# A change to a kernel

A Trainium2 kernel in Tile. Each change is traced through the code before it is run; then its result is given, and at the end why.

## The inputs

The reference program's inputs, by name, type and shape:

~~~text
x: float32 [8, 8, 256, 256]
L0_conv_fc0_w: float32 [4, 10, 4]
L0_conv_fc0_b: float32 [40]
L0_conv_w_w: float32 [4, 4, 10, 10]
L0_conv_w_b: float32 [4, 40]
L0_conv_sp_w1: float32 [4, 4, 10, 10, 12, 12, 2]
L0_conv_sp_w2: float32 [4, 4, 10, 10, 12, 12, 2]
L0_conv_betas: float32 [4, 4]
L0_conv_fc1_w: float32 [4, 128, 10]
L0_conv_fc1_b: float32 [512]
L0_conv_fc2_w: float32 [4, 2, 128]
L0_conv_fc2_b: float32 [8]
~~~

## The kernel

This version passes the check below. Parts that the changes do not touch are left out, as marked.

~~~python
from contextlib import ExitStack
import numpy as np
import concourse.bass as bass
import concourse.tile as tile
from concourse import mybir
from concourse.masks import make_identity
from concourse._compat import with_exitstack
F32 = mybir.dt.float32
I32 = mybir.dt.int32
AF = mybir.ActivationFunctionType
ALU = mybir.AluOpType
AX = mybir.AxisListType
PSUM = bass.MemoryType.PSUM
NB = 8
C = 8
HW = 256
NPIX = HW * HW
G = 4
WID = 10
NM = 12
HID = 128
EPS = 1e-5
PAD = -2.0
BIG = 3.0e38
NBLK = 3
NCH = 11
NQ = 4
NO = 3
CS = 2 * NCH
PIX = 2 * HW
DR = 2
STEPS = 128
BEHIND = mybir.DependencyInfo(mybir.DependencyClass.Sync, mybir.DependencyReason.DATA)
REST = ("ff", "f", "f", "fC", "fc"), ("f", "fc", "ffC", "ff", "fc")
@with_exitstack
def fno_dilate_kernel(ctx: ExitStack, tc: tile.TileContext, a: dict, out: bass.AP):
    nc = tc.nc
    mm = nc.tensor.matmul
    PE, DVE = mybir.EngineType.PE, mybir.EngineType.DVE
    ACT, SP = mybir.EngineType.Activation, mybir.EngineType.SP
    const = ctx.enter_context(tc.tile_pool(name="const", bufs=1))
    sb = ctx.enter_context(tc.tile_pool(name="sb", bufs=2))
    ps = ctx.enter_context(tc.tile_pool(name="ps", bufs=2, space=PSUM))
    dram = ctx.enter_context(tc.tile_pool(name="dram", bufs=2, space=bass.MemoryType.DRAM))
    def ps_a(name):
        return ps.tile([128, 512], F32, tag="one", bufs=2, name=name)
    def ps_tri(name):
        return ps.tile([128, 3, 512], F32, tag="tri", bufs=2, name=name)
    def ps_four(name):
        one, tri = ps_a(f"{name}_0"), ps_tri(f"{name}_1")
        return one, tri, [one] + [tri[:, i, :] for i in range(3)]
    def part(i):
        return slice(32 * i, 32 * i + 32)
    n_img = a["x"].shape[0]
    turned = const.tile([128, 3, 2048], F32, tag="turned", name="turned")
    def load_x(b):
        for i in range(2):
            nc.sync.dma_start(turned[:, i], a["xw"][b, :, i])
    def load(name, shape, eng=nc.gpsimd):
        t = const.tile(list(shape), F32, tag=f"c_{name}", name=f"c_{name}")
        eng.dma_start(t, a[name])
        return t
    load_x(0)
    beta_p = load("beta_p", (128, 4))
    beta_a = const.tile([128, 4 * G], F32, tag="c_beta_a", name="c_beta_a")
    nc.gpsimd.dma_start(beta_a, a["beta"].partition_broadcast(128))
    ident = const.tile([128, 128], F32, tag="ident", name="ident")
    make_identity(nc, ident)
    grp = load("grp", (128, 128), nc.sync)
    fw = load("fw", (128, 2, 32), nc.sync)
    fw8 = load("fw8", (128, 8, 32), nc.sync)
    stack = load("stack", (128, 32), nc.sync)
    fc0x = load("fc0x", (128, 6))
    fc0c = load("fc0c", (128, 2, 32))
    wbd = load("wbd", (128, 4 * NO, G))
    wt = load("wt", (128, 4, G, 32))
    er = load("er", (128, 2, 32), nc.sync)
    unf = load("unf", (128, 3, 32), nc.sync)
    avg = const.tile([128, 128], F32, tag="avg", name="avg")
    nc.vector.memset(avg, 1.0 / 128)
    xe = load("xe", (128, 6, G, 5), nc.sync)
    wext = const.tile([128, G, WID, 5], F32, tag="c_wext", name="c_wext")
    nc.sync.dma_start(wext.rearrange("p g o j -> p (g o j)"), a["wext"].partition_broadcast(128))
    cz = load("cz", (128, 5, NO, G))
    fold = load("fold", (128, 3, 32))
    rowg = load("rowg", (128, NBLK, NQ, CS))
    binv = load("binv", (128, HW))
    eb = load("eb", (128, NBLK, 32))
    bias3 = load("bias3", (128, 1))
    w1 = load("w1", (128, NBLK, HID))
    w2 = load("w2", (128, G, 47))
    b2 = load("b2", (128, 1))
    edge = load("edge", (128, 4))
    h = const.tile([128, NCH, NQ, PIX], F32, tag="h", name="h")
    yin = const.tile([128, DR + 2, HW + 2], F32, tag="yin", name="yin")
    nc.vector.memset(yin, -BIG)
    y_rows = [dram.tile([C * HW + 2, HW], F32, tag=f"y{i}", bufs=1, name=f"y_rows{i}") for i in range(2)]
    for t in y_rows:
        for r in (0, C * HW + 1):
            nc.gpsimd.dma_start(t[r : r + 1], yin[0:1, 0, :HW])
    zt = const.tile([128, CS, NQ, 32], F32, tag="zt", name="zt")
    nc.vector.memset(zt[:, :, :, NBLK * WID :], 0.0)
    fz = const.tile([128, NO, G, 32], F32, tag="fz", name="fz")
    nc.vector.memset(fz, 0.0)
    fs = const.tile([128, 4, 3, 3, NO, G], F32, tag="fs", name="fs")
    nc.vector.memset(fs, 0.0)
    dc = const.tile([128, 32], F32, tag="dc", name="dc")
    nc.vector.memset(dc, 0.0)
    def softplus(t, n, name):
        e = const.tile([128, n], F32, tag=f"{name}_e", name=f"{name}_e")
        nc.vector.tensor_scalar(e, t, -1.0, None, ALU.mult)
        nc.vector.tensor_tensor(e, e, t, ALU.max)
        nc.scalar.activation(e, e, AF.Exp, scale=-1.0)
        nc.vector.tensor_scalar(e, e, 1.0, None, ALU.add)
        nc.scalar.activation(e, e, AF.Ln)
        sp = const.tile([128, n], F32, tag=f"{name}_sp", name=f"{name}_sp")
        nc.vector.tensor_scalar(sp, t, 0.0, None, ALU.max)
        nc.vector.tensor_tensor(sp, sp, e, ALU.add)
        nc.vector.tensor_scalar(sp, sp, 1e-20, None, ALU.max)
        rs = const.tile([128, n], F32, tag=f"{name}_rs", name=f"{name}_rs")
        nc.vector.tensor_scalar(rs, sp, 1.1, None, ALU.mult)
        nc.vector.reciprocal(rs, rs)
        return sp, rs
    sp_p, rs_p = softplus(beta_p, 4, "bp")
    sp_a, rs_a = softplus(beta_a, 4 * G, "ba")
    io = const.tile([128, 4 * G], F32, tag="io", name="io")
    nc.vector.tensor_copy(io[:, 0:4], sp_a[:, 0:4])
    nc.vector.tensor_tensor(io[:, 4:12], sp_a[:, 4:12], rs_a[:, 0:8], ALU.mult)
    nc.vector.tensor_copy(io[:, 12:16], rs_a[:, 8:12])
    nc.vector.tensor_scalar(w1, w1, sp_p[:, 3:4], None, ALU.mult)
    for g in range(G):
        nc.vector.tensor_scalar(w2[:, g, :], w2[:, g, :], rs_a[:, 12 + g : 13 + g], None, ALU.mult)
    wc = const.tile([128, 32], F32, tag="wc", name="wc")
    p = ps_tri("p_wc")
    for g in range(G):
        mm(p[32 * g : 32 * g + 6, 0, :32], fc0x[part(g), :], wt[part(g), 0, g, :], start=True, stop=True)
    for i in range(2):
        for r in range(4):
            mm(p[part(r), 1, NO * G * i : NO * G * (i + 1)], fc0c[:, i, :], wbd[:, NO * r : NO * (r + 1), :],
               start=True, stop=True)
    nc.vector.memset(wc, 0.0)
    for g in range(G):
        gs = slice(32 * g, 32 * g + 6)
        nc.vector.tensor_scalar(wc[gs, :], p[gs, 0, :32], sp_p[gs, 0:1], None, ALU.mult)
    wm = wbd
    nc.vector.memset(wm, 0.0)
    for g in range(G):
        nc.vector.tensor_scalar(wm[32 * g : 32 * g + 2, :WID, g], wc[32 * g : 32 * g + 2, :WID], -1.0, None, ALU.mult)
    cv = const.tile([128, 2, NO, G], F32, tag="cv", name="cv")
    nc.vector.tensor_tensor(
        cv.rearrange("p i o g -> p (i o) g"), p[:, 1, : 2 * NO * G].rearrange("p (i g) -> p i g", g=G),
        sp_a[:, 0:4].unsqueeze(1).to_broadcast([128, 2 * NO, G]), ALU.mult,
    )
    for l in range(3):
        nc.vector.tensor_tensor(
            cz[:, l], cz[:, l], sp_a[:, 4 * l : 4 * l + 4].unsqueeze(1).to_broadcast([128, NO, G]), ALU.mult,
        )
    nc.vector.tensor_tensor(cz[:, 0], cz[:, 0], cv[:, 0], ALU.add)
    nc.vector.tensor_copy(cz[:, 4], cv[:, 1])
    nc.vector.tensor_tensor(
        wt, wt, io.rearrange("p (l g) -> p l g", l=4).unsqueeze(3).to_broadcast([128, 4, G, 32]), ALU.mult,
    )
    nc.vector.tensor_tensor(
        wext.rearrange("p g o j -> p g (o j)"), wext.rearrange("p g o j -> p g (o j)"),
        io[:, 0:4].unsqueeze(2).to_broadcast([128, G, 5 * WID]), ALU.mult,
    )
    alone = [True]
    def copy_banks(pairs, by_act):
        done = []
        for i, (dst, src) in enumerate(pairs):
            if i in by_act:
                ins = nc.scalar.activation(dst, src, AF.Identity).ins
            else:
                ins = nc.vector.tensor_copy(dst, src).ins
            for other in done:
                if other.engine != ins.engine:
                    tc.declare_no_dep(ins, other, reason="two engines read banks of one tile and write apart")
            done.append(ins)
    def stats_end(st, name, out_):
        mv = sb.tile([128, 2], F32, tag="mv", name=f"mv_{name}")
# ... lines 181 to 183 left out
        p = ps_tri(f"p_st_{name}")[:, 0, :]
        mm(p[:, 0:1], grp, mv[:, 0:1], start=True, stop=True)
        mr = sb.tile([128, 2], F32, tag="mr", bufs=4, name=f"mr_{name}")
        nc.vector.tensor_copy(mr[:, 0:1], p[:, 0:1])
        d = sb.tile([128, 1], F32, tag="d", name=f"d_{name}")
        nc.vector.tensor_tensor(d, mv[:, 0:1], mr[:, 0:1], ALU.subtract)
        nc.vector.scalar_tensor_tensor(mv[:, 1:2], d, d, mv[:, 1:2], ALU.mult, ALU.add)
        yield
        yield
        q = ps_tri(f"p_sv_{name}")[:, 0, :]
        mm(q[:, 0:1], grp, mv[:, 1:2], start=True, stop=True)
        v, r = mv[:, 0:1], mr[:, 1:2]
        nc.vector.tensor_scalar(v, q[:, 0:1], EPS, None, ALU.add)
# ... lines 197 to 199 left out
    def rsqrt(v, r, d):
        nc.vector.tensor_scalar(r.bitcast(I32), v.bitcast(I32), -0.5, float(0x5F3759DF), ALU.mult, ALU.add)
        nc.vector.tensor_scalar(v, v, -0.5, None, ALU.mult)
        for _ in range(4):
            nc.vector.tensor_tensor(d, r, r, ALU.mult)
            nc.vector.tensor_tensor(d, d, v, ALU.mult)
            nc.vector.scalar_tensor_tensor(r, d, 1.5, r, ALU.add, ALU.mult)
    def group_means(p, v):
        mm(p[:, 0:G], avg, v, start=True, stop=True)
        for g in range(G):
            mm(p[part(g), G : G + 1], avg[:, 0:32], v[:, g : g + 1], start=True, stop=True)
    def spectrum_x(b, out_):
        x = turned[:, 0:2].rearrange("p i (g f) -> p i g f", g=G)
        st = sb.tile([128, G, 2, 6], F32, tag="bn", bufs=1, name=f"bn_x{b}")
# ... lines 214 to 217 left out
        mv = sb.tile([128, G, 2], F32, tag="mvx", name=f"mv_x{b}")
# ... lines 219 to 225 left out
        mr = sb.tile([128, 2, G + 1], F32, tag="mrx", name=f"mr_x{b}")
        d = sb.tile([128, 2, G + 1], F32, tag="dx", bufs=1, name=f"d_x{b}")
# ... lines 228 to 270 left out
        cols = a3.rearrange("p g (j k) -> p g j k", j=2)
# ... lines 272 to 285 left out
        bt = sb.tile([128, 2, 3, G, WID], F32, tag="B", bufs=1, name=f"B_{b}_0")
# ... lines 287 to 297 left out
        yield
    def spectrum_table(k, term):
        return 0 if k == term else (1 if k == 0 else 2)
    def windows(g):
        v = zt[:, 0:16, g, : NBLK * WID].rearrange("p r i -> p i r")
        (pp, pn), (i0, i1), (r0, r1) = [tuple(x) for x in v.ap]
        return bass.AP(v.tensor, v.offset, [[pp, pn], [i0, i1], [(CS - 16) * r0, 2], [r0, r1]])
    def spectrum_h(b, l, out_):
        rows = turned.rearrange("p t f -> p (t f)")[:, : NBLK * WID * 128]
        view = rows.rearrange("p (g i k) -> p i g k", g=G, k=32)
        for g in range(G):
            nc.vector.transpose(
                rows[:, 960 * g : 960 * (g + 1)].rearrange("p (i r) -> p i r", r=32), windows(g))
            yield "f" if g % 2 else "fc"
        yield "fc"
        p = ps_a(f"p_b_{b}_{l}")
        for term in range(2):
            for blk in range(NBLK):
                for q in range(4):
                    k0 = 12 * term + 3 * q
                    mm(p[part(q), 120 * term : 120 * term + 120], eb[:, blk, :],
                       view[:, WID * blk : WID * (blk + 1), :, k0 : k0 + 3], start=blk == 0, stop=blk == NBLK - 1)
        half = turned[:, 2, 0:360].rearrange("p (t k g i) -> p t k g i", t=3, k=3, g=G)
        s = io[:, 4 * l : 4 * l + 4].unsqueeze(1).unsqueeze(3).to_broadcast([128, 3, G, WID])
        src = [p[:, 120 * t : 120 * t + 120].rearrange("p (i g k) -> p k g i", i=WID, g=G) for t in range(2)]
        for t in range(2):
            nc.vector.tensor_tensor(half[:, t], src[t], s, ALU.mult)
        nc.vector.tensor_scalar(half[:, 2], half[:, 0], -1.0, None, ALU.mult)
        yield "f"
        for i in range(2):
            for q in range(4):
                mm(p[part(q), 240:480], unf[part(q), i, :],
                   half[part(q), i : i + 2].rearrange("p t k g i -> p (t k g i)"), start=i == 0, stop=i == 1)
        bt = sb.tile([128, 2, 3, G, WID], F32, tag="B", bufs=1, name=f"B_{b}_{l}")
        nc.vector.tensor_copy(bt.rearrange("p t k g i -> p (t k g i)"), p[:, 240:480])
        out_["bt"] = bt
    def load_sw(l, k):
        t = sb.tile([128, G, 2 * WID, WID], F32, tag="sw", bufs=3)
        nc.sync.dma_start(t.rearrange("p g m i -> p (g m i)"), a["spw"][l, k])
        return t
    def mix(b, l, out_):
        s = [sb.tile([128, 3, 2, WID, G], F32, tag=f"S{i}", bufs=1, name=f"S{i}_{b}_{l}") for i in range(2)]
        bt, sw = out_["bt"], out_["sw"]
        for n in range(12):
            k, k2 = n // 4, n // 2 % 2
            pr = turned[:, 2, 1024 * k2 : 1024 * k2 + 800].rearrange("p (g m i) -> p g m i", g=G, i=WID)
            if n % 2 == 0:
                nc.vector.tensor_tensor(
                    pr, sw[k], bt[:, k2, k].unsqueeze(2).to_broadcast([128, G, 2 * WID, WID]), ALU.mult)
            else:
                nc.vector.tensor_reduce(
                    s[k2][:, k].rearrange("p s o g -> p (s o) g"),
                    pr.rearrange("p g m i -> p m g i"), AX.X, ALU.add,
                )
            if l == 0:
                if n % 2 or n > 7:
                    yield
            elif n not in (0, 2, 6, 10):
                yield {1: "fc", 4: "fC", 7: "fC", 9: "fC"}.get(n, "f")
            if n == 2 and l == 3 and b + 1 < n_img:
                load_x(b + 1)
        for i, (x, y, op) in enumerate((
                (s[0][:, :, 0], s[1][:, :, 1], ALU.subtract), (s[0][:, :, 1], s[1][:, :, 0], ALU.add),
                (s[1][:, :, 1], s[0][:, :, 0], ALU.subtract))):
            three = [t[:, :, :9].rearrange("p k (r o) g -> p k r (o g)", r=3) for t in (x, y)]
            nc.vector.tensor_tensor(fs[:, 0:3, i].rearrange("p r k o g -> p k r (o g)"), *three, op)
            nc.vector.tensor_tensor(fs[:, 3, i, :, 0], x[:, :, 9], y[:, :, 9], op)
        yield "fc"
        n_f = 6 * NO * G
        if l > 0:
            nc.vector.tensor_copy(fz[:, :, :, 24], cz[:, l])
        if l < 2:
            nc.vector.tensor_copy(fz[:, :, :, 25], cz[:, 4 if l == 0 else 3])
        one, tri, banks = ps_four(f"p_f_{b}_{l}")
        for term in range(2):
            for r in range(4):
                for q in range(4):
                    mm(banks[q][part(r), :n_f], fold[part(q), term, :],
                       fs[part(q), r, term : term + 2].rearrange("p t k o g -> p (t k o g)"),
                       start=term == 0, stop=term == 1)
        if l == 0:
            mr = out_["mr"]
            nc.vector.tensor_tensor(dc[:, 0:1], mr[:, 0:1], mr[:, 1:2], ALU.mult)
            out_["wcn"] = sb.tile([128, 32], F32, tag="wcn", bufs=1, name=f"wcn_{b}")
            nc.vector.tensor_scalar(out_["wcn"], wc, mr[:, 1:2], None, ALU.mult)
            for r in range(4):
                mm(one[part(r), n_f : n_f + NO * G], dc, wm[:, NO * r : NO * (r + 1), :], start=True, stop=True)
        cols = fz.rearrange("p o g c -> p (o g) c")
        nc.vector.tensor_copy(
            cols[:, :, 6:24].rearrange("p x (q c) -> p q c x", q=3),
            tri[:, :, :n_f].rearrange("p q (c x) -> p q c x", c=6))
        nc.vector.tensor_copy(
            cols[:, :, 0:6].rearrange("p x c -> p c x"), one[:, :n_f].rearrange("p (c x) -> p c x", c=6))
        if l == 0:
            nc.vector.tensor_tensor(
                fz[:, :, :, 24], one[:, n_f : n_f + NO * G].rearrange("p (o g) -> p o g", o=NO), cz[:, 0], ALU.add)
    def rows_of(b, l, side):
        zv = zt[:, :, :, : NBLK * WID].rearrange("p r f (n o) -> p o n r f", n=NBLK)
        if l % 2:
            hold()
        yield "ffc"
        for oi in range(NO):
            name = f"p_g_{b}_{l}_{oi}"
            if oi == 0:
                one, tri, banks = ps_four(name)
            else:
                tri = ps_tri(name)
                banks = [tri[:, r, :] for r in range(3)]
            if l % 2 == 0:
                for r, p in enumerate(banks):
                    mm(p[:, : NBLK * CS * NQ], fz[part(r), oi].rearrange("p g k -> p (g k)"),
                       rowg[part(r)].rearrange("p n j r -> p (n j r)"), start=True, stop=True)
            else:
                for g in range(G):
                    for j in range(NQ):
                        for r, p in enumerate(banks):
                            last = mm(p[part(j), NBLK * CS * g : NBLK * CS * (g + 1)], fz[part(r), oi, g, :],
                               rowg[part(r), :, j, :], start=True, stop=True)
            n = NBLK * CS * NQ
            pairs = []
            for r in (1, 2, 3, 0) if oi == 0 else (0, 1, 2):
                src = banks[r][:, :n]
                if l % 2 == 0:
                    dst = zv[:, NO * r + oi].rearrange("p n r f -> p n f r")
                    src = src.rearrange("p (n f r) -> p n f r", n=NBLK, r=CS)
                else:
                    dst = zv[:, NO * r + oi].rearrange("p n r f -> p f n r")
                    src = src.rearrange("p (f n r) -> p f n r", f=NQ, n=NBLK)
                pairs.append((dst, src))
            by_act = (1, 3) if alone[0] or l % 2 and oi == 0 else ()
            copy_banks(pairs, by_act if oi < 2 else (0, 2))
            yield "fcf"[oi]
            if l == 3 and oi != 1:
                next(side, None)
        if l % 2:
            hold(last)
        if l < 3:
            yield "t"
    def read_x(b, c):
        if b < n_img:
            for g in range(G):
                nc.sync.dma_start(h[32 * g : 32 * g + 6, c].rearrange("p f w -> p (f w)"), a["xp"][b, c, g])
    def layer(b, l, out_, stored, side, ahead):
        group_in_f = l % 2 == 1
        def turn(c, halves=(0, 1)):
            dst = turned[:, c % 3].rearrange("p (s f x) -> p f s x", s=2, f=NQ)
            for i in halves:
                nc.vector.transpose(
                    dst[:, 2 * i : 2 * i + 2], h[:, c, 2 * i : 2 * i + 2].rearrange("p f (s x) -> p f s x", s=2))
        def chunks_of(k):
            return sorted(range(2 * k, min(2 * k + 2, NCH)), key=lambda c: c % 3)
        def transform(k):
            cs = chunks_of(k)
            n, lo = len(cs), cs[0] % 3
            step = cs[-1] % 3 - lo if n == 2 else 1
            t = turned[:, lo : lo + step * (n - 1) + 1 : step].rearrange("p n (r v i) -> p n r v i", r=2 * NQ, v=8)
            one, tri, banks = ps_four(f"p_d_{b}_{l}_{k}")
            for v in range(8):
                for q in range(NQ):
                    mm(banks[q][part(v % 4), : 240 * n], fw8[part(q), v, :],
                       t[part(q), :, :, v, : NBLK * WID], start=v < 4, stop=v >= 4)
            e = turned[:, (2 * k + 1) % 3, : 960 * n].rearrange("p (q x) -> p q x", q=NQ)
            nc.vector.tensor_copy(e[:, 0], one[:, : 240 * n])
            nc.scalar.activation(e[:, 1:4], tri[:, :, : 240 * n], AF.Identity)
        def gather(k):
            cs = chunks_of(k)
            n = len(cs)
            e = turned[:, (2 * k + 1) % 3, : 960 * n].rearrange("p (q r f i) -> p q r f i", q=NQ, r=2 * n, f=NQ)
            p = ps_a(f"p_u_{b}_{l}_{k}")
            for g in range(NQ):
                m = e[:, :, :, g].rearrange("p q r i -> p r q i") if group_in_f else e[:, g]
                mm(p[part(g), : 240 * n], stack, m, start=True, stop=True)
            src = p[:, : 240 * n].rearrange("p (r g i) -> p r g i", r=2 * n, g=G)
            if cs == sorted(cs):
                nc.vector.tensor_copy(zt[:, 4 * k : 4 * k + 2 * n, :, : NBLK * WID], src)
            else:
                for i, c in enumerate(cs):
                    nc.vector.tensor_copy(zt[:, 2 * c : 2 * c + 2, :, : NBLK * WID], src[:, 2 * i : 2 * i + 2])
        def burst(c):
            one, tri, banks = ps_four(f"p_z_{b}_{l}_{c}")
            for f in range(NQ):
                for q in range(NQ):
                    o = banks[q][part(f), :]
                    if l == 0:
                        k = slice(32 * q, 32 * q + 6)
                        mm(o, wcn[k, :], h[k, c, f, :], start=True, stop=False)
                    else:
# ... lines 485 to 517 left out
        for k in range((NCH + 1) // 2):
# ... lines 519 to 532 left out
            if k == 0:
# ... lines 534 to 537 left out
                yield "cf"
                continue
            if k == 1:
                turn(1)
# ... lines 542 to 548 left out
                turn(3, (1,))
                continue
            yield "ft" if pair else "f"
            turn(c)
            transform(k - 1)
            yield "t"
            if pair:
                burst(c + 1)
                yield "t"
                turn(c + 1, (0,))
            yield "fc"
            if pair:
                turn(c + 1, (1,))
# ... lines 562 to 566 left out
    def start(b, out_):
        if b < n_img:
            if b == 0:
                out_["sw"] = [load_sw(0, k) for k in range(3)]
            yield from spectrum_x(b, out_)
            yield from mix(b, 0, out_)
    def rest(b, then):
        c = 0 if b == 0 else NCH - 4
        for n, _ in enumerate(then):
            yield REST[b > 0][n]
            for _ in range(2 if b == 0 else 1):
                if c < NCH:
                    read_x(b + 1, c)
                    c += 1
        for i in range(c, NCH):
            read_x(b + 1, i)
    def layers(b, stored, d, then, ahead):
        for l in range(4):
            if l > 0:
                yield from spectrum_h(b, l, d)
                yield from mix(b, l, d)
            yield from rows_of(b, l, then)
            yield from layer(b, l, d, stored, then, ahead)
        yield "stored"
        yield from rest(b, then)
    spare = h.rearrange("p c f w -> p (c f w)")
    ya = spare[:, : 18 * (HW + 2)].rearrange("p (r w) -> p r w", r=18)
    ma = spare[:, 6144 : 6144 + 18 * HW].rearrange("p (r w) -> p r w", r=18)
    oa = spare[:, 12288 : 12288 + 16 * HW].rearrange("p (r w) -> p r w", r=16)
    def across(r0, r1):
        m = ma[:, r0:r1]
        nc.vector.tensor_tensor(m, ya[:, r0:r1, 0:HW], ya[:, r0:r1, 1 : HW + 1], ALU.max)
        nc.vector.tensor_tensor(m, m, ya[:, r0:r1, 2 : HW + 2], ALU.max)
    def down(r0, r1):
        o = oa[:, r0:r1]
        nc.vector.tensor_tensor(o, ma[:, r0:r1], ma[:, r0 + 1 : r1 + 1], ALU.max)
        nc.vector.tensor_tensor(o, o, ma[:, r0 + 2 : r1 + 2], ALU.max)
    def dilate_early(t):
        across(1 + 2 * t, 3 + 2 * t)
        if t == 0:
            nc.gpsimd.dma_start(ya[0:127, 17, 1 : HW + 1], ya[1:128, 1, 1 : HW + 1])
        else:
            down(2 * t - 1, 2 * t + 1)
        if t == 3:
            nc.vector.tensor_scalar(ya[:, 17, :], ya[:, 17, :], edge[:, 1:2], None, ALU.min)
            across(17, 18)
        if t == 7:
            nc.gpsimd.dma_start(ya[1:128, 0, 1 : HW + 1], ya[0:127, 16, 1 : HW + 1])
            down(15, 16)
    def dilate_last(b, stats):
        d = {}
        yield from stats_end(stats, f"y{b}", d)
        mr = d["mr"]
        nc.vector.tensor_scalar(ya[:, 0, :], ya[:, 0, :], edge[:, 0:1], None, ALU.min)
        across(0, 1)
        down(0, 1)
        nc.vector.tensor_scalar(oa, oa, mr[:, 0:1], mr[:, 1:2], ALU.subtract, ALU.mult)
        for w in (0, HW - 1):
            nc.vector.tensor_scalar(oa[:, :, w : w + 1], oa[:, :, w : w + 1], PAD, None, ALU.max)
        for i, r in enumerate((0, 15)):
            nc.vector.tensor_scalar(oa[:, r, :], oa[:, r, :], edge[:, 2 + i : 3 + i], None, ALU.max)
        o_rows = out[b].rearrange("c (p r w) -> (c p) r w", p=16, r=16)
        for i in range(4):
            r = slice(4 * i, 4 * i + 4)
            nc.vector.tensor_tensor(oa[:, r], oa[:, r], ya[:, 4 * i + 1 : 4 * i + 5, 1 : HW + 1], ALU.add)
            (nc.sync, nc.gpsimd)[i % 2].dma_start(o_rows[:, r], oa[:, r])
        yield
    held = [None]
    def now_or_later(f):
        if held[0] is None:
            f()
        else:
            held[0].append(f)
    def hold(after=None):
        due, held[0] = held[0], [] if after is None else None
        for f in due or ():
            tc.add_manual_dep(f().ins, after.ins.name, BEHIND, reason="load behind the rows")
    sums_due = []
    def sum_up():
        while sums_due:
            sums_due.pop(0)()
    def head(b, stored, stats):
        hs, acts, box, done = {}, {}, {}, [0, 0]
        last = b + 1 == n_img
# ... lines 651 to 653 left out
        def load_state(k):
            if k < NQ * NCH:
                j, c = k // NCH, k % NCH
                hs[k] = sb.tile([128, PIX], F32, tag="hs", bufs=4, name=f"hs_{b}_{k}")
                now_or_later(lambda: nc.sync.dma_start(hs[k], stored[c][:, PIX * j : PIX * (j + 1)]))
        def load_y(t):
            if t < 8:
                if last:
                    y = ya[:, 1 + 2 * t : 3 + 2 * t, 1 : HW + 1]
                else:
                    y = sb.tile([128, 512], F32, tag="yp", name=f"y_{b}_{t}")
                    y = y.rearrange("p (s w) -> p s w", s=2)
                box[t] = y
                now_or_later(lambda: nc.sync.dma_start(
                    y, a["x"][b].rearrange("c (p t s w) -> (c p) t s w", p=16, t=8, s=2)[:, t]))
        def first():
# ... lines 670 to 674 left out
            act = sb.tile([128, G, 512], F32, tag="act", bufs=4, name=f"act_{b}_{n}")
# ... lines 676 to 709 left out
        def ahead(n):
            load_state(n)
            if n == 1:
                load_y(0)
        return done, first, second, ahead
    def dilate(b, stats):
# ... lines 716 to 720 left out
        for r in range(0, 16, DR):
# ... lines 722 to 730 left out
            m = sb.tile([128, DR + 2, HW], F32, tag="m", bufs=1, name=f"m_{b}_{r}")
# ... lines 732 to 735 left out
            o = sb.tile([128, DR, HW], F32, tag="o", bufs=1, name=f"o_{b}_{r}")
# ... lines 737 to 750 left out
        for i, (b, (done, first, second, _)) in enumerate(heads):
# ... lines 752 to 762 left out
    def tail():
        if tails and next(tails[0], tails) is tails:
            tails.pop(0)
    stats_of = {}
    with tc.manual_schedule(engines={PE, DVE, ACT, SP}):
        d = {}
        for _ in start(0, d):
            pass
        for b in range(n_img):
            stored = [dram.tile([128, NQ * PIX], F32, tag=f"hs{c}", name=f"stored_{b}_{c}") for c in range(NCH)]
            nxt, new, n_ready = {}, None, 0
            for n in layers(b, stored, d, start(b + 1, nxt), nxt):
                if n == "ready":
                    if new is None:
                        if b + 1 < n_img:
                            stats_of[b] = sb.tile([128, 8, 6], F32, tag="bn_y", name=f"bn_y{b}")
# ... lines 779 to 793 left out
        while heads:
            for kind in "ffc":
                if heads:
                    step(kind)
# ... lines 798 to 801 left out
def _angle(n):
    return 2.0 * np.pi * (np.asarray(n, np.int64) % HW) / HW
def _row_of():
    rows = np.full((NBLK, NQ, NCH, 2), -1)
    for n in range(HW // 2):
        j, c, blk = n // 32, n % 32 // 3, n % 32 % 3
        rows[blk, j, c] = 16 * (n % 16) + 2 * (n // 16) + np.arange(2)
    return rows
def _tables():
    f32 = np.float32
    w, ky = np.arange(HW), np.arange(NM)
    kx = np.concatenate([np.arange(NM), np.arange(HW - NM, HW)])
    row_of = _row_of()
    real = row_of >= 0
    fw = np.zeros((HW, 32))
    fw[:, :NM] = np.cos(_angle(np.outer(w, ky)))
    fw[:, NM : 2 * NM] = -np.sin(_angle(np.outer(w, ky)))
    fw8 = np.tile(fw.reshape(8, 32, 32).transpose(1, 0, 2), (4, 1, 1))
    fw = fw.reshape(2, 128, 32).transpose(1, 0, 2)
    half = np.arange(NM + 1)
    er = np.zeros((HW, 32))
    er[:, : NM + 1] = np.cos(_angle(np.outer(w, half)))
    er[:, NM + 1 : 2 * NM + 1] = np.sin(_angle(np.outer(w, half[1:])))
    er = er.reshape(2, 128, 32).transpose(1, 0, 2)
    unf = np.zeros((4, 32, 3, 32))
    for i in range(2 * NM):
        m, sign = (i, 1.0) if i < NM else (2 * NM - i, -1.0)
        unf[:, m, 0, i] = 1.0
        if m:
            unf[:, NM + m, 1, i], unf[:, NM + m, 2, i] = sign, -sign
    full = np.zeros((HW, 32))
    full[:, : NM + 1] = np.cos(_angle(np.outer(w, half)))
    full[:, NM + 1 : 2 * NM + 1] = np.sin(_angle(np.outer(w, half[1:])))
    eh = np.where(real[..., None], full[row_of], 0.0).reshape(NBLK, NQ, CS, 32).transpose(1, 2, 0, 3)
    eb = np.zeros((NQ, 32, NBLK, 32))
    eb[:, :16], eb[:, 48 - CS :] = eh[:, :16], eh[:, 16:]
    line = np.linspace(0.0, 1.0, HW).astype(f32)
    rowg = np.zeros((4, 32) + row_of.shape)
    n = np.arange(NM + 1)
    ang = _angle(n[:, None, None, None, None] * row_of)
    rowg[:, : NM + 1] = np.where(real, np.cos(ang), 0.0)
    rowg[:, NM + 1 : 2 * NM + 1] = np.where(real, np.sin(ang), 0.0)[1:]
    rowg[:, 2 * NM + 1] = np.where(real, line[row_of], 0.0)
    fold = np.zeros((4, 32, 3, 32))
    for i in range(2 * NM):
        m, sign = (i, 1.0) if i < NM else (2 * NM - i, -1.0)
        fold[:, i, 0, m] = 1.0
        if m:
            fold[:, i, 1, NM + m], fold[:, i, 2, NM + m] = -sign, sign
    binv = np.zeros((4, 32, HW))
    c = np.where(ky == 0, 1.0, 2.0)[:, None] / NPIX
    at = 6 * (ky // 3) + ky % 3
    binv[:, at] = c * np.cos(_angle(np.outer(ky, w)))
    binv[:, at + 3] = -c * np.sin(_angle(np.outer(ky, w)))
    binv[:, 2 * NM] = 1.0
    binv[:, 2 * NM + 1] = line
    planes = [np.broadcast_to(line[:, None], (HW, HW)), np.broadcast_to(line, (HW, HW)), np.ones((HW, HW))]
    xe = np.zeros((4, 32, 2, 3, G, 5))
    for j, v in enumerate(planes):
        f = np.fft.fft2(v.astype(np.float64))[kx][:, :NM].reshape(2 * NM, 4, 3).transpose(1, 0, 2)
        xe[:, : 2 * NM, 0, :, :, 2 + j] = f.real[..., None]
        xe[:, : 2 * NM, 1, :, :, 2 + j] = f.imag[..., None]
    p = np.arange(128)
    grp = (p[:, None] // 32 == p // 32) / 32.0
    edge = np.zeros((128, 4))
    top, bottom = p % 16 == 0, p % 16 == 15
    edge[:, 0], edge[:, 1] = np.where(top, -BIG, BIG), np.where(bottom, -BIG, BIG)
    edge[:, 2], edge[:, 3] = np.where(top, PAD, -BIG), np.where(bottom, PAD, -BIG)
    tables = {
        "fw": fw, "fw8": fw8, "stack": np.tile(np.eye(32), (4, 1)), "er": er, "unf": unf.reshape(128, 3, 32),
        "eb": eb.reshape(128, NBLK, 32),
        "rowg": rowg.reshape(128, NBLK, NQ, CS),
        "fold": fold.reshape(128, 3, 32), "binv": binv.reshape(128, HW),
        "xe": xe.reshape(128, 6, G, 5), "grp": grp, "edge": edge,
    }
    return {k: np.ascontiguousarray(v, f32) for k, v in tables.items()}
def _layout(x, fc0_w, fc0_b, w_w, w_b, sp_w1, sp_w2, betas, fc1_w, fc1_b, fc2_w, fc2_b):
    z = lambda *s: np.zeros(s, np.float32)
    fc0x, fc0c, wbd, wt = z(128, 6), z(128, 2, 32), z(128, 4 * NO, G), z(128, 4, G, 32)
    bias3, beta_p, cz = z(128, 1), z(128, 4), z(4, 32, 5, NO, G)
    w1, w2, b2 = z(128, NBLK, HID), z(HID, G, 47), z(128, 1)
    for o in range(WID):
        cz[o // NO, 0, :3, o % NO] = w_b[:3].reshape(3, G, WID)[:, :, o]
    for g in range(G):
        beta_p[32 * g : 32 * g + 32] = betas[:, g]
        bias3[32 * g + 30] = 1.0
        w1[32 * g + 30] = fc1_b[HID * g : HID * (g + 1)]
        s = slice(32 * g, 32 * g + WID)
        fc0c[s, 0, 0], fc0c[s, 0, 25] = fc0_b[WID * g : WID * (g + 1)], fc0_w[g, :, 2]
        fc0c[s, 1, 0] = fc0_w[g, :, 3]
        wbd[s, :WID, g] = w_w[0, g].T
        for blk in range(NBLK):
            o = slice(WID * blk, WID * (blk + 1))
            s = slice(32 * g + WID * blk, 32 * g + WID * (blk + 1))
            fc0x[s, 2 * blk : 2 * blk + 2] = fc0_w[g, :, 0:2]
            bias3[s, 0] = w_b[3, WID * g : WID * (g + 1)]
            w1[s, blk] = fc1_w[g].T
            for q in range(NQ):
                wt[32 * q + WID * blk : 32 * q + WID * (blk + 1), :, g, o] = w_w[:, g].transpose(2, 0, 1)
        w2[:, g, 15], w2[:, g, 31] = fc2_w[g, 0], fc2_w[g, 1]
    b2[:, 0] = np.repeat(fc2_b, 16)
    spw = z(4, 3, 4, 32, G, 2, WID, WID)
    for n, w in enumerate((sp_w1, sp_w2)):
        v = w.reshape(4, G, WID, WID, NM, 4, 3, 2).transpose(0, 6, 5, 4, 1, 7, 3, 2)
        spw[:, :, :, NM * n : NM * (n + 1)] = v
    rows = np.where(_row_of() < 0, 0, _row_of()).transpose(2, 0, 1, 3)
    xp = x.reshape(-1, G, 2, HW, HW)[:, :, :, rows]
    xp = xp.transpose(0, 3, 1, 4, 2, 5, 6, 7)
    return {
        "x": np.ascontiguousarray(x).reshape(x.shape[0], C, NPIX),
        "xw": np.ascontiguousarray(x.reshape(-1, C, 2, 128, HW).transpose(0, 3, 2, 1, 4)).reshape(-1, 128, 2, C * HW),
        "xp": np.ascontiguousarray(xp).reshape(x.shape[0], NCH, G, 6, NQ * PIX),
        "fc0x": fc0x, "fc0c": fc0c, "wbd": wbd, "cz": cz.reshape(128, 5, NO, G), "wt": wt, "bias3": bias3,
        "beta_p": beta_p, "w1": w1, "w2": w2, "b2": b2,
        "beta": np.ascontiguousarray(betas).reshape(1, 16),
        "wext": np.concatenate([fc0_w, fc0_b.reshape(G, WID, 1)], 2).reshape(1, 200),
        "spw": spw.reshape(4, 3, 128, -1),
    }
def kernel(**inputs):
    import concourse.bacc as bacc
    from concourse.bass_utils import run_bass_kernel_spmd as run
    given = {k.replace("L0_conv_", ""): np.asarray(v) for k, v in inputs.items()}
    arrays = {f"in_{k}": np.ascontiguousarray(v) for k, v in {**_tables(), **_layout(**given)}.items()}
    n_img = given["x"].shape[0]
    nc = bacc.Bacc("TRN2", target_bir_lowering=False, num_devices=1)
    aps = {
        k[3:]: nc.dram_tensor(k, v.shape, mybir.dt.from_np(v.dtype), kind="ExternalInput").ap()
        for k, v in arrays.items()
    }
    out = nc.dram_tensor("out", (n_img, C, NPIX), F32, kind="ExternalOutput").ap()
    with tile.TileContext(nc) as tc:
        fno_dilate_kernel(tc, aps, out)
    r = run(nc, [arrays], core_ids=[0])
    return r.results[0]["out"].reshape(n_img, C, HW, HW)
~~~

## The check

Each version is built for the chip and then run in the instruction-level simulator with its race detector on. The run must end, and the outputs must be finite and agree with the reference within bounds. A version can fail by a data race, a semaphore race, a deadlock, NaN or inf, wrong values, a read of memory that it has not written, or a refusal by the build. The simulator fills memory that was never written with NaN and refuses most reads of bytes that still belong to an earlier tile. Tile gives a tile its slot at its first write; tiles of one tag take their slots in the order in which the code first writes them, while other ready work may be reordered; a deadlock over slots is found when the kernel is built.

## Change 1, to the kernel above

~~~diff
--- before.py
+++ after.py
@@ -81,9 +81,10 @@
     xe = load("xe", (128, 6, G, 5), nc.sync)
     wext = const.tile([128, G, WID, 5], F32, tag="c_wext", name="c_wext")
     nc.sync.dma_start(wext.rearrange("p g o j -> p (g o j)"), a["wext"].partition_broadcast(128))
-    cz = load("cz", (128, 5, NO, G))
-    fold = load("fold", (128, 3, 32))
-    rowg = load("rowg", (128, NBLK, NQ, CS))
+    cz = load("cz", (128, 48))
+    cz, cz1 = cz[:, : 3 * NO * G].rearrange("p (l o g) -> p l o g", l=3, o=NO), cz[:, 3 * NO * G : 3 * NO * G + WID]
+    fold = load("fold", (128, 2, 32))
+    rowg = load("rowg", (128, NQ, 2, NBLK * CS))
     binv = load("binv", (128, HW))
     eb = load("eb", (128, NBLK, 32))
     bias3 = load("bias3", (128, 1))
@@ -104,6 +105,9 @@
     nc.vector.memset(fz, 0.0)
     fs = const.tile([128, 4, 3, 3, NO, G], F32, tag="fs", name="fs")
     nc.vector.memset(fs, 0.0)
+    fz2 = fz.rearrange("p o g c -> p (o g) c")[:, :WID]
+    fs2 = fs.rearrange("p r i k o g -> p (r i k o g)")[:, : 4 * 9 * WID]
+    fs2 = fs2.rearrange("p (g i k o) -> p g i k o", g=G, i=3, k=3)
     dc = const.tile([128, 32], F32, tag="dc", name="dc")
     nc.vector.memset(dc, 0.0)
     def softplus(t, n, name):
@@ -151,12 +155,13 @@
         cv.rearrange("p i o g -> p (i o) g"), p[:, 1, : 2 * NO * G].rearrange("p (i g) -> p i g", g=G),
         sp_a[:, 0:4].unsqueeze(1).to_broadcast([128, 2 * NO, G]), ALU.mult,
     )
-    for l in range(3):
+    for i, l in enumerate((0, 2)):
         nc.vector.tensor_tensor(
-            cz[:, l], cz[:, l], sp_a[:, 4 * l : 4 * l + 4].unsqueeze(1).to_broadcast([128, NO, G]), ALU.mult,
+            cz[:, i], cz[:, i], sp_a[:, 4 * l : 4 * l + 4].unsqueeze(1).to_broadcast([128, NO, G]), ALU.mult,
         )
     nc.vector.tensor_tensor(cz[:, 0], cz[:, 0], cv[:, 0], ALU.add)
-    nc.vector.tensor_copy(cz[:, 4], cv[:, 1])
+    nc.vector.tensor_copy(cz[:, 2], cv[:, 1])
+    nc.vector.tensor_scalar(cz1, cz1, sp_p[:, 1:2], None, ALU.mult)
     nc.vector.tensor_tensor(
         wt, wt, io.rearrange("p (l g) -> p l g", l=4).unsqueeze(3).to_broadcast([128, 4, G, 32]), ALU.mult,
     )
@@ -359,21 +364,34 @@
         for i, (x, y, op) in enumerate((
                 (s[0][:, :, 0], s[1][:, :, 1], ALU.subtract), (s[0][:, :, 1], s[1][:, :, 0], ALU.add),
                 (s[1][:, :, 1], s[0][:, :, 0], ALU.subtract))):
+            if l % 2:
+                nc.vector.tensor_tensor(fs2[:, :, i].rearrange("p g k o -> p k o g"), x, y, op)
+                continue
             three = [t[:, :, :9].rearrange("p k (r o) g -> p k r (o g)", r=3) for t in (x, y)]
             nc.vector.tensor_tensor(fs[:, 0:3, i].rearrange("p r k o g -> p k r (o g)"), *three, op)
             nc.vector.tensor_tensor(fs[:, 3, i, :, 0], x[:, :, 9], y[:, :, 9], op)
         yield "fc"
-        n_f = 6 * NO * G
-        if l > 0:
-            nc.vector.tensor_copy(fz[:, :, :, 24], cz[:, l])
-        if l < 2:
-            nc.vector.tensor_copy(fz[:, :, :, 25], cz[:, 4 if l == 0 else 3])
+        if l % 2:
+            src, cols = fs2.rearrange("p g i k o -> p g i (k o)"), fz2
+            nc.vector.memset(fz2[:, :, 25], 0.0)
+            if l == 1:
+                nc.vector.tensor_copy(fz2[:, :, 24], cz1)
+            else:
+                nc.vector.memset(fz2[:, :, 24], 0.0)
+        else:
+            src, cols = fs.rearrange("p r i k o g -> p r i (k o g)"), fz.rearrange("p o g c -> p (o g) c")
+            if l == 2:
+                nc.vector.tensor_copy(fz[:, :, :, 24], cz[:, 1])
+                nc.vector.memset(fz[:, :, :, 25], 0.0)
+            else:
+                nc.vector.tensor_copy(fz[:, :, :, 25], cz[:, 2])
+        n_f = 6 * cols.shape[1]
         one, tri, banks = ps_four(f"p_f_{b}_{l}")
         for term in range(2):
             for r in range(4):
                 for q in range(4):
                     mm(banks[q][part(r), :n_f], fold[part(q), term, :],
-                       fs[part(q), r, term : term + 2].rearrange("p t k o g -> p (t k o g)"),
+                       src[part(q), r, term : term + 2].rearrange("p t x -> p (t x)"),
                        start=term == 0, stop=term == 1)
         if l == 0:
             mr = out_["mr"]
@@ -382,7 +400,6 @@
             nc.vector.tensor_scalar(out_["wcn"], wc, mr[:, 1:2], None, ALU.mult)
             for r in range(4):
                 mm(one[part(r), n_f : n_f + NO * G], dc, wm[:, NO * r : NO * (r + 1), :], start=True, stop=True)
-        cols = fz.rearrange("p o g c -> p (o g) c")
         nc.vector.tensor_copy(
             cols[:, :, 6:24].rearrange("p x (q c) -> p q c x", q=3),
             tri[:, :, :n_f].rearrange("p q (c x) -> p q c x", c=6))
@@ -391,10 +408,9 @@
         if l == 0:
             nc.vector.tensor_tensor(
                 fz[:, :, :, 24], one[:, n_f : n_f + NO * G].rearrange("p (o g) -> p o g", o=NO), cz[:, 0], ALU.add)
-    def rows_of(b, l, side):
-        zv = zt[:, :, :, : NBLK * WID].rearrange("p r f (n o) -> p o n r f", n=NBLK)
-        if l % 2:
-            hold()
+    def rows_even(b, l):
+        zv = zt[:, :, :, : NBLK * WID].rearrange("p r f (n o) -> p o n f r", n=NBLK)
+        n = NBLK * CS * NQ
         yield "ffc"
         for oi in range(NO):
             name = f"p_g_{b}_{l}_{oi}"
@@ -403,34 +419,43 @@
             else:
                 tri = ps_tri(name)
                 banks = [tri[:, r, :] for r in range(3)]
-            if l % 2 == 0:
-                for r, p in enumerate(banks):
-                    mm(p[:, : NBLK * CS * NQ], fz[part(r), oi].rearrange("p g k -> p (g k)"),
-                       rowg[part(r)].rearrange("p n j r -> p (n j r)"), start=True, stop=True)
-            else:
-                for g in range(G):
+            for r, p in enumerate(banks):
+                mm(p[:, :n], fz[part(r), oi].rearrange("p g k -> p (g k)"),
+                   rowg[part(r), :, r % 2, :], start=True, stop=True)
+            pairs = [(zv[:, NO * r + oi], banks[r][:, :n].rearrange("p (f n r) -> p n f r", n=NBLK, r=CS))
+                     for r in ((1, 2, 3, 0) if oi == 0 else (0, 1, 2))]
+            copy_banks(pairs, (0, 2) if oi == 2 else (1, 3) if alone[0] else ())
+            yield "fcf"[oi]
+        if l < 3:
+            yield "t"
+    def rows_odd(b, l, side):
+        zv = zt[:, :, :, : NBLK * WID].rearrange("p r g (n o) -> p g o n r", n=NBLK)
+        hold()
+        yield "ffc"
+        for part_of, by_act, kinds in ((((0, 1, 2), (3, 4, 5)), (3, 5, 7), "fc"), (((9,), (6, 7, 8)), (1, 2, 4), "f")):
+            one, tri, banks = ps_four(f"p_g_{b}_{l}_{part_of[0][0]}")
+            pairs = []
+            for i, os in enumerate(part_of):
+                for at, o in enumerate(os):
                     for j in range(NQ):
-                        for r, p in enumerate(banks):
-                            last = mm(p[part(j), NBLK * CS * g : NBLK * CS * (g + 1)], fz[part(r), oi, g, :],
-                               rowg[part(r), :, j, :], start=True, stop=True)
-            n = NBLK * CS * NQ
-            pairs = []
-            for r in (1, 2, 3, 0) if oi == 0 else (0, 1, 2):
-                src = banks[r][:, :n]
-                if l % 2 == 0:
-                    dst = zv[:, NO * r + oi].rearrange("p n r f -> p n f r")
-                    src = src.rearrange("p (n f r) -> p n f r", n=NBLK, r=CS)
-                else:
-                    dst = zv[:, NO * r + oi].rearrange("p n r f -> p f n r")
-                    src = src.rearrange("p (f n r) -> p f n r", f=NQ, n=NBLK)
-                pairs.append((dst, src))
-            by_act = (1, 3) if alone[0] or l % 2 and oi == 0 else ()
-            copy_banks(pairs, by_act if oi < 2 else (0, 2))
-            yield "fcf"[oi]
-            if l == 3 and oi != 1:
+                        for k in range(2):
+                            two = slice(64 * k, 64 * k + 64)
+                            last = mm(banks[2 * i + k][part(j), 2 * NBLK * CS * at : 2 * NBLK * CS * (at + 1)],
+                                      fz2[two, o, :], rowg[two, j].rearrange("p g x -> p (g x)"),
+                                      start=True, stop=True)
+                for k in range(2):
+                    src = banks[2 * i + k][:, : 2 * NBLK * CS * len(os)]
+                    src = src.rearrange("p (o g n r) -> p g o n r", g=2, n=NBLK, r=CS)
+                    dst = zv[:, 2 * k : 2 * k + 2, os[0] : os[-1] + 1]
+                    if len(os) == 1:
+                        pairs.append((dst[:, :, 0], src[:, :, 0]))
+                    else:
+                        pairs += [(dst[:, g], src[:, g]) for g in range(2)]
+            copy_banks(pairs, by_act)
+            yield kinds
+            if l == 3:
                 next(side, None)
-        if l % 2:
-            hold(last)
+        hold(last)
         if l < 3:
             yield "t"
     def read_x(b, c):
@@ -585,7 +610,7 @@
             if l > 0:
                 yield from spectrum_h(b, l, d)
                 yield from mix(b, l, d)
-            yield from rows_of(b, l, then)
+            yield from rows_odd(b, l, then) if l % 2 else rows_even(b, l)
             yield from layer(b, l, d, stored, then, ahead)
         yield "stored"
         yield from rest(b, then)
@@ -836,12 +861,17 @@
     eb = np.zeros((NQ, 32, NBLK, 32))
     eb[:, :16], eb[:, 48 - CS :] = eh[:, :16], eh[:, 16:]
     line = np.linspace(0.0, 1.0, HW).astype(f32)
+    row_of = row_of.transpose(1, 0, 2, 3)
+    real = row_of >= 0
     rowg = np.zeros((4, 32) + row_of.shape)
     n = np.arange(NM + 1)
     ang = _angle(n[:, None, None, None, None] * row_of)
     rowg[:, : NM + 1] = np.where(real, np.cos(ang), 0.0)
     rowg[:, NM + 1 : 2 * NM + 1] = np.where(real, np.sin(ang), 0.0)[1:]
     rowg[:, 2 * NM + 1] = np.where(real, line[row_of], 0.0)
+    two = np.zeros((4, 32, NQ, 2, NBLK * CS))
+    for g in range(G):
+        two[g, :, :, g % 2] = rowg[g].reshape(32, NQ, NBLK * CS)
     fold = np.zeros((4, 32, 3, 32))
     for i in range(2 * NM):
         m, sign = (i, 1.0) if i < NM else (2 * NM - i, -1.0)
@@ -870,18 +900,20 @@
     tables = {
         "fw": fw, "fw8": fw8, "stack": np.tile(np.eye(32), (4, 1)), "er": er, "unf": unf.reshape(128, 3, 32),
         "eb": eb.reshape(128, NBLK, 32),
-        "rowg": rowg.reshape(128, NBLK, NQ, CS),
-        "fold": fold.reshape(128, 3, 32), "binv": binv.reshape(128, HW),
+        "rowg": two.reshape(128, NQ, 2, NBLK * CS),
+        "fold": fold[:, :, :2].reshape(128, 2, 32), "binv": binv.reshape(128, HW),
         "xe": xe.reshape(128, 6, G, 5), "grp": grp, "edge": edge,
     }
     return {k: np.ascontiguousarray(v, f32) for k, v in tables.items()}
 def _layout(x, fc0_w, fc0_b, w_w, w_b, sp_w1, sp_w2, betas, fc1_w, fc1_b, fc2_w, fc2_b):
     z = lambda *s: np.zeros(s, np.float32)
     fc0x, fc0c, wbd, wt = z(128, 6), z(128, 2, 32), z(128, 4 * NO, G), z(128, 4, G, 32)
-    bias3, beta_p, cz = z(128, 1), z(128, 4), z(4, 32, 5, NO, G)
+    bias3, beta_p, cz = z(128, 1), z(128, 4), z(4, 32, 3, NO, G)
     w1, w2, b2 = z(128, NBLK, HID), z(HID, G, 47), z(128, 1)
+    cz1 = z(128, NO * G)
+    cz1[::32, :WID] = w_b[1].reshape(G, WID)
     for o in range(WID):
-        cz[o // NO, 0, :3, o % NO] = w_b[:3].reshape(3, G, WID)[:, :, o]
+        cz[o // NO, 0, :2, o % NO] = w_b[0:3:2].reshape(2, G, WID)[:, :, o]
     for g in range(G):
         beta_p[32 * g : 32 * g + 32] = betas[:, g]
         bias3[32 * g + 30] = 1.0
@@ -911,7 +943,7 @@
         "x": np.ascontiguousarray(x).reshape(x.shape[0], C, NPIX),
         "xw": np.ascontiguousarray(x.reshape(-1, C, 2, 128, HW).transpose(0, 3, 2, 1, 4)).reshape(-1, 128, 2, C * HW),
         "xp": np.ascontiguousarray(xp).reshape(x.shape[0], NCH, G, 6, NQ * PIX),
-        "fc0x": fc0x, "fc0c": fc0c, "wbd": wbd, "cz": cz.reshape(128, 5, NO, G), "wt": wt, "bias3": bias3,
+        "fc0x": fc0x, "fc0c": fc0c, "wbd": wbd, "cz": np.concatenate([cz.reshape(128, -1), cz1], 1), "wt": wt, "bias3": bias3,
         "beta_p": beta_p, "w1": w1, "w2": w2, "b2": b2,
         "beta": np.ascontiguousarray(betas).reshape(1, 16),
         "wext": np.concatenate([fc0_w, fc0_b.reshape(G, WID, 1)], 2).reshape(1, 200),
~~~

### Trace

1. The hunks in order.
- Loads: `cz` becomes (128, 48), viewed as `cz` [3, 3, 4] and `cz1` (columns 36..45); `fold` (128, 2, 32); `rowg` (128, 4, 2, 66).
- New views `fz2` [128, 10, 32] of `fz` and `fs2` [128, 4, 3, 3, 10] of `fs`.
- Setup: `cz` slots 0, 1 scaled for layers 0, 2; slot 2 takes `cv[:, 1]`; `cz1` scaled by `sp_p[:, 1:2]`.
- `mix`: odd layers write `fs2` and `fz2`, `n_f` = 60; `cols` moves up.
- `rows_of` splits into `rows_even` and `rows_odd` (64-row matmuls, tags `one` and `tri`).
- `layers` picks by parity.
- Host: `row_of` transposed, block table `two`, `cz1` appended.

2. Host tables. After the transpose `row_of` is (j, blk, c, 2), so `rowg[g].reshape(32, NQ, 66)` orders columns (n, r) for each j. `two[g]` holds the table in slot `g % 2` and zeros in the other. `eb` and `eh` are built above the transpose. `binv`, `xe` and `edge` do not use `row_of`. `cz` slots 0, 1 take `w_b[0]`, `w_b[2]`; 36 + 12 = 48 columns match the load. `mix` indexes `fold` with `term` 0 and 1 only, so the dropped slot has no printed reader. Whether left-out lines of `layer`, `burst` or `spectrum_x` read `cz`, `fold` or `rowg` is not printed.

3. `cz1`. It is nonzero on partitions 0, 32, 64, 96, with group g on partition 32g. `beta_p[32g:32g+32] = betas[:, g]`, so `sp_p[:, 1:2]` is the layer-1 factor of group g, the same value the old code took from `sp_a[:, 4:8]`. In odd layers the quadrant of `fz2` is g (step 4) and row 0 of the quadrant is the cos(0) row, so the bias lands where the old `cz[:, 1]` put it.

4. Odd `mix`. `x` has shape (k=3, o=10, g=4); `fs2[:, :, i]` rearranged to "p k o g" has the same. Three values of i cover all 360 columns. `src[part(q), r, term:term+2]` gives 2·30 = 60 columns with r now meaning g; t steps 30 over a run of 30, so the merge is contiguous. The order is (t, k, o), so "(c x)" with c = 6, x = 10 matches the copies into `fz2[:, :, 6:24]` and `[:, :, 0:6]`. Flags: each (bank q, quadrant r) gets one `start` at term 0 and one add at term 1, and no other `start` hits that region between them.

5. Do the odd writes spoil what even layers need as zero? `fs` has r stride 108; `fs2` covers 0..359, so it reaches 324..359, which is r = 3, i = 0, including o = 1, 2 that the memset left zero. At layer 2, and layer 0 of the next image, `fs[:, 3, 0, :, 0]` is rewritten but o = 1, 2 keep finite odd-layer values. Matmul columns are independent, so these reach only `fz` quadrant 3, o = 1, 2. `rows_even` reads `fz[part(3), oi]` only for oi = 0, since `banks` has three entries for oi = 1, 2. The stale values are never consumed.

6. `fz` columns by layer. Layer 0 writes 25 from `cz[:, 2]` and 24 after the `dc` matmul. Layer 1 writes rows 0..9 of columns 0..25, all that `rows_odd` reads besides columns 26..31, which stay at the first memset. Layer 2 writes 24 from `cz[:, 1]` and zeroes 25 on all 12 rows. Layer 3 zeroes both, as old `cz[:, 3]` did. Every column has a writer in the layer that reads it.

7. `rows_even`. `rowg[part(r), :, r % 2, :]` picks the filled slot: 4 runs of 66, 264 columns ≤ 512, order (f, n, r). The copy pairs "p n f r" with `zv[:, 3r + oi]` in (n, f, r). `by_act` equals the old value for even l. Each row tile r has its own bank, as before.

8. `rows_odd` values. `fz2[two, o, :]` is [64, 32], starting at partition 0 or 64; `rowg[two, j]` is [64, 132]. Quadrant 2k feeds columns 0..65 and quadrant 2k+1 feeds 66..131, so local g means group 2k + g, written to `zv[:, 2k + g]`. At `at` = 2 the columns are 264..395, inside the bank. Channels: (0,1,2), (3,4,5), (9), (6,7,8) cover all ten. Each matmul has `start` and `stop`. By the Trainium skill, PSUM — Partial Sum Buffer, a start clears bits and not data, so earlier columns survive.

9. Row tiles against banks. k = 0 writes banks 0 and 2, k = 1 writes banks 1 and 3. The same page warns that different row tiles must not write one bank together; here each bank sees one row tile per round. The second round takes new tiles, and reuse follows Tile's release.

10. `copy_banks` declares no dependency between any ACT and DVE pair, so a bank read by both would collide. Round 1: pairs 0,1 bank 0; 2,3 bank 1; 4,5 bank 2; 6,7 bank 3. `by_act` (3, 5, 7) puts pair 2 on DVE and pair 3 on ACT, both reading `banks[1]` = `tri[:, 0]`, all 128 partitions, at disjoint columns. Pairs 4/5 on bank 2 and 6/7 on bank 3 split likewise. `tc.declare_no_dep(ins, other, ...)` removes the edge between each. In the old code every pair was one whole bank, so no bank had two readers.

11. Does something else order them? Pair 2 and pair 3 both wait only on the matmuls into `tri`. Their destinations `dst[:, 0]` and `dst[:, 1]` are different groups of `zt`. No printed line makes ACT's pair 3 wait on DVE's pair 2. The PSUM page states that a ScalarE read with a VectorE read on one bank and quadrant collides, disjoint columns included. Nothing orders these two reads on any schedule.

12. Round 2, checked: pair 0 bank 0, pair 1 bank 1 (single channel), pairs 2,3 bank 2, pairs 4,5 bank 3. `by_act` (1, 2, 4) splits bank 2 (ACT pair 2, DVE pair 3) and bank 3 (ACT pair 4, DVE pair 5), the same fault.

13. Remaining places. `hold()` and `hold(last)` keep their pairing, and `next(side, None)` runs twice at l = 3, as before. Yield kinds change from "f", "c", "f" to "fc", "f", the same letters; how `step` consumes them is left out. SBUF: `rowg` grows from 1056 to 2112 bytes per partition, `fold` shrinks 128 and `cz` 48, net +880.

14. Weighing. Values, layouts and first writes close. The split looks chosen on purpose, but it leaves two engines reading one PSUM bank with the edge removed, first at image 0, layer 1, pairs 2 and 3. That bank conflict should be met first, provided the detector counts read against read. An overflow from 880 bytes is possible and ranks lower. If reads are not counted, the version would pass.

Verdict before the run: it fails with a data race (chance of passing: 42 in 100).

### Result

The version failed with a data race.

~~~text
PsumBankConflict: PSUM bank conflict (core 0): Activation READ(p_g_0_1_0_1_1153) and the earlier DVE READ(p_g_0_1_0_1_1153) both use PSUM bank 3, partitions 0-31, and nothing orders them: the earlier instruction is DVE instruction #194 and engine Activation is only synchronized with DVE instructions through #191.
Prior Instruction I-1204 : DVE TensorCopy wait:S[PE_49]>=692 out=[dt.float32@zt_133_set+64:[[2816, 128], [1, 3], [10, 3], [128, 22]]] in=[dt.float32@p_g_0_1_0_1_1153_set:[[1536, 128], [132, 3], [1, 66]]] 
Current Instruction I-1205 : ACT Activation wait:S[PE_49]>=692 out=[dt.float32@zt_133_set+96:[[2816, 128], [1, 3], [10, 3], [128, 22]]] in=[dt.float32@p_g_0_1_0_1_1153_set+66:[[1536, 128], [132, 3], [1, 66]], 0, 1, 0] func=ActivationFunctionType.Identity 
~~~

## Trying a fix

Step 10 found this fault. `p_g_0_1_0_1` is the `tri` tile of image 0, layer 1: the message's I-1204 is pair 2 and I-1205 pair 3, which starts 66 columns further in `banks[1]`. Step 12's round 2 tuple has the same slip and needs mending too.

~~~diff
--- before.py
+++ after.py
@@ -433,5 +433,6 @@
         hold()
         yield "ffc"
-        for part_of, by_act, kinds in ((((0, 1, 2), (3, 4, 5)), (3, 5, 7), "fc"), (((9,), (6, 7, 8)), (1, 2, 4), "f")):
+        for part_of, by_act, kinds in (
+                (((0, 1, 2), (3, 4, 5)), (2, 3, 6, 7), "fc"), (((9,), (6, 7, 8)), (1, 4, 5), "f")):
             one, tri, banks = ps_four(f"p_g_{b}_{l}_{part_of[0][0]}")
             pairs = []
~~~

In round 1 ACT now reads all of banks 1 and 3 and DVE all of banks 0 and 2; round 2 divides the same way. No bank keeps two readers, so the edges that `copy_banks` removes guard only reads of different banks of one tile and disjoint writes to `zt`. No tile or space is added, and ACT takes one more copy in round 1. What remains is a later fault behind the first, in values or in the held loads; the trace found none. Chance of passing: 88 in 100.

The patched version passed the check.

The run confirms that one reader for each bank clears the message, and that no later fault follows in values, held loads or space; the patched version was not run on a chip. The patch cures the fault and adds no ordering edge. It gives up only the sharing of one bank's copies between ACT and DVE, which was the fault. The round 2 tuple was mended in the same line and not tested alone.

## Why change 1 failed

The rule, from the message and from the Trainium skill, PSUM — Partial Sum Buffer, which agree: two engines must not access one PSUM bank and quadrant unordered, reads and disjoint columns included. `copy_banks` drops the edges between ACT and DVE in the original kernel too; there each pair in `rows_of` had a bank to itself.

A chip would be harmed when the reads overlap: that page reports a collision error and mostly wrong read data (not run here).

The trace in hindsight. Step 10 decided it, with the right cause; steps 11 and 14 named pairs 2 and 3 at image 0, layer 1, as the message does.

Step 6 is false in "Every column has a writer in the layer that reads it": columns 26..31 are written only by the opening `memset(fz, 0.0)`. This is harmless. Step 3's "the bias lands where the old `cz[:, 1]` put it" holds only for row 0 of a quadrant and column 24: the old bias of channel o sat in quadrant o // 3, the new one sits in quadrant g, as `rows_odd` needs. This is harmless too.

The message settles step 14's doubt: read against read counts, so 42 was too high. The build accepted the 880 bytes. Step 2 (other readers of `cz`, `fold`, `rowg`) and step 13 (`step`) rested on left-out lines; the patched version keeps those changes and passed. The other splits in steps 10 and 12 were not run separately.

To carry over. When a change cuts PSUM evacuation into more copies than banks and a helper declares no dependency between ACT and DVE copies, map each copy index to its bank and check that every bank has a single reading engine, or that its two engines read different quadrants or are ordered by something else.
